# A change to a kernel

A Trainium2 kernel in raw Bass. Each change is traced through the code before it is run; then its result is given, and at the end why.

## The inputs

The reference program's inputs, by name, type and shape:

~~~text
x: float32 [8, 256, 256]
itok_B_6_14: int32 [8]
condB_dt: float32 [8]
L0_cond_ln_g: float32 [256]
L0_cond_ln_b: float32 [256]
L0_cond_subj_emb: float32 [32, 64]
L0_cond_hyp_w1: float32 [64, 128]
L0_cond_hyp_b1: float32 [128]
L0_cond_hyp_w2: float32 [128, 128]
L0_cond_hyp_b2: float32 [128]
L0_cond_sty_w1: float32 [128, 64]
L0_cond_sty_b1: float32 [64]
L0_cond_sty_w2: float32 [64, 512]
L0_cond_sty_b2: float32 [512]
L0_cond_router_w: float32 [256, 8]
L0_cond_exp_w1: float32 [8, 256, 1024]
L0_cond_exp_b1: float32 [8, 1024]
L0_cond_exp_w2: float32 [8, 1024, 256]
L0_cond_exp_b2: float32 [8, 256]
L1_cond_A_grid: float32 [2, 256, 256]
L1_cond_B_grid: float32 [3, 256, 256]
~~~

## The kernel

This version passes the check below. Parts that the changes do not touch are left out, as marked.

~~~python
from contextlib import ExitStack
import numpy as np
import concourse.bass as bass
from concourse import mybir
ALU = mybir.AluOpType
ACT = mybir.ActivationFunctionType
F32 = mybir.dt.float32
F32R = mybir.dt.float32r
BF16 = mybir.dt.bfloat16
I32 = mybir.dt.int32
AX_X = mybir.AxisListType.X
P = 128
NB, T, D = 8, 256, 256
N = NB * T
NJ = N // P
KD = D // P
E, FF, TOPK = 8, 1024, 2
S_SUB, SE, SH = 32, 64, 128
FB = FF // P
ST = 256
TB = ST // P
NS = N * TOPK // ST + E - 1
NC = NS * TB
BANKS = FB // 2
EMPTY = 8192.0
C_IDENT = 0
C_BEFORE = C_IDENT + P
C_EXPERT = C_BEFORE + P
C_SLOT = C_EXPERT + NJ * E
C_COL = C_SLOT + NS * E
C_ROW = C_COL + NC
C_JC = C_ROW + P
C_PART = C_JC + TOPK * NJ
C_D1 = C_PART + 2
C_D2 = C_D1 + KD * T
C_EDGE = C_D2 + KD * T
C_ALL = C_EDGE + 32
def stencil(n):
    d1, d2 = np.zeros((n, n)), np.zeros((n, n))
    for i in range(1, n - 1):
        d1[i, i - 1], d1[i, i + 1] = -0.5, 0.5
        d2[i, i - 1], d2[i, i], d2[i, i + 1] = 1, -2, 1
    d1[0, :3] = [-1.5, 2, -0.5]
    d1[-1, -3:] = [0.5, -2, 1.5]
    d2[0, :4] = [2, -5, 4, -1]
    d2[-1, -4:] = [-1, 4, -5, 2]
    return d1, d2
def constants():
# ... lines 49 to 52 left out
    c[:, C_EXPERT:C_EXPERT + NJ * E] = np.tile(np.arange(E), NJ)
# ... lines 54 to 66 left out
SMALL = {}
# ... lines 68 to 72 left out
SMALL_ALL = sum(v[1] for v in SMALL.values())
def pack(inputs):
    out = np.zeros((P, SMALL_ALL), np.float32)
    for name, (rows, cols, at) in SMALL.items():
        a = np.asarray(inputs["L0_cond_" + name])
        if name == "router_w":
            a = a.reshape(KD, P, E).transpose(1, 0, 2)
        elif a.ndim == 1 and cols > 1:
            a = a.reshape(cols, P).T
        out[:rows, at:at + cols] = a.reshape(rows, cols)
    return out
def moe_then_stencil(nc, x, ids, dt, exp_w1, exp_b1, exp_w2, exp_b2, a_grid, b_grid, small, consts, out):
    h_rows = nc.dram_tensor("h_rows", (N, D), F32, kind="Internal").ap()
    y_rows = nc.dram_tensor("y_rows", (TOPK * N, D), F32, kind="Internal").ap()
    ctx = ExitStack()
    with ctx:
        def sb(name, shape, dt_=F32):
            return ctx.enter_context(nc.sbuf_tensor(name, shape, dt_))
        def sem(name):
            return ctx.enter_context(nc.semaphore(name))
        banks = [ctx.enter_context(nc.psum_tensor(f"bank{i}", [P, 512], F32)) for i in range(8)]
        x_sb = sb("x_sb", [P, NJ, D])
        cst = sb("cst", [P, C_ALL])
# ... lines 96 to 102 left out
        b2_all = sb("b2_all", [P, E, D])
        b1_all = sb("b1_all", [P, E, FB])
        grid = sb("grid", [P, 5, KD, D])
        gr = sb("gr", [P, 3, KD * D])
        dt_b = sb("dt_b", [P, NB])
        with ExitStack() as phase:
            def own(name, shape, dt_=F32):
                return phase.enter_context(nc.sbuf_tensor(name, shape, dt_))
# ... lines 111 to 121 left out
        w1_raw = [raw_a[:, i, :] for i in range(2)]
        w2_raw = [raw_b[:, i, :] for i in range(2)]
        with ExitStack() as phase:
            def own(name, shape, dt_=F32):
                return phase.enter_context(nc.sbuf_tensor(name, shape, dt_))
# ... lines 127 to 196 left out
        def part(name):
            rows, cols, at = SMALL[name]
            return small_sb[0:rows, at:at + cols]
# ... lines 200 to 203 left out
        with ExitStack() as phase:
            def own(name, shape, dt_=F32):
                return phase.enter_context(nc.sbuf_tensor(name, shape, dt_))
            Y1, Y2, FV, F0, PA, PB, CC, U1, U2, PP, PQ, PR, SM, TT, OUT = (
                [own(f"{n}_{par}", [P, 4 * D])[:, :] for par in range(2)]
                for n in ("t_y1", "t_y2", "t_f", "t_f0", "t_a0f", "t_b2f", "t_d1b2f", "t_u1", "t_b0f", "t_pf",
                          "t_qf", "t_b1f", "t_cols", "t_new", "t_out"))
            edge_w = own("edge_w", [P, 2, KD, 8])
            edge_t = own("edge_t", [P, KD, 8])
            edge_p = own("edge_p", [P, 2, 2, 4, 2, 4])
        x_in = [sem(f"x_in{i}") for i in range(4)]
        cst_in = sem("cst_in")
        sty_in = sem("sty_in")
        exp_in = sem("exp_in")
        grid_in = sem("grid_in")
        chain = sem("chain")
        half_set = sem("half_set")
        var1_ok = sem("var1_ok")
        rs1_ok = sem("rs1_ok")
        z_ok = sem("z_ok")
        fwd_t = sem("fwd_t")
        pre_ok = sem("pre_ok")
        var2_ok = sem("var2_ok")
        rs2_ok = sem("rs2_ok")
        ht_ok = sem("ht_ok")
        logits_ok = sem("logits_ok")
        back_t = sem("back_t")
        htok_ok = sem("htok_ok")
        hrows_out = sem("hrows_out")
        sty_pe = sem("sty_pe")
        sty_act = sem("sty_act")
        sty_dve = sem("sty_dve")
# ... lines 236 to 240 left out
        ohrow_ok = sem("ohrow_ok")
        perm_mm = sem("perm_mm")
        e_ok = sem("e_ok")
        w1_in = [sem(f"w1_in{i}") for i in range(2)]
        w2_in = [sem(f"w2_in{i}") for i in range(2)]
        w1_hi, w1_lo, w2_hi, w2_lo = sem("w1_hi"), sem("w1_lo"), sem("w2_hi"), sem("w2_lo")
        h_hi, h_lo = sem("h_hi"), sem("h_lo")
        b1_ok = sem("b1_ok")
        l1_done, relu_ok, hid_hi, hid_lo, l2_done = (sem("l1_done"), sem("relu_ok"), sem("hid_hi"),
                                                     sem("hid_lo"), sem("l2_done"))
        pool_go = sem("pool_go")
        tr_done, y_ok = sem("tr_done"), sem("y_ok")
        src_ok, dst_ok = sem("src_ok"), sem("dst_ok")
# ... lines 254 to 268 left out
        NPAIR = NB // 2
        LOOP = range(1, (NS - 1) // 2)
        assert NS % 2 == 1
        @block.sync
        def _(sp):
            for i in range(4):
                sp.dma_start(x_sb[:, 4 * i:4 * i + 4, :], x_tok[:, 4 * i:4 * i + 4, :]).then_inc(x_in[i], 16)
            for b in range(NB):
                sp.wait_ge(htok_ok, b + 1)
                sp.dma_start(h_rows_tok[:, 2 * b:2 * b + 2, :], h_tok[:, 2 * b:2 * b + 2, :]).then_inc(hrows_out, 16)
            def weights(s, par, ring):
                e = sp.value_load(e_idx[0:1, bass.DynSlice(s, 1)], min_val=0, max_val=E - 1)
                if ring:
                    sp.wait_ge(w1_hi, s - 1)
                    sp.wait_ge(w1_lo, s - 1)
                sp.dma_start(w1_raw[par].rearrange("p (k f) -> p k f", k=KD),
                             w1_of[:, bass.DynSlice(e, 1), :, :].rearrange("p e k f -> p (e k) f")
                             ).then_inc(w1_in[par], 16)
                if ring:
                    sp.wait_ge(w2_hi, s - 1)
                    sp.wait_ge(w2_lo, s - 1)
                sp.dma_start(w2_raw[par], w2_of[:, bass.DynSlice(e, 1), :].rearrange("p e n -> p (e n)")
                             ).then_inc(w2_in[par], 16)
            sp.wait_ge(e_ok, 1)
            sp.wait_ge(back_t, NB)
            weights(0, 0, False)
            weights(1, 1, False)
            with sp.Fori(1, LOOP.stop) as m:
                for par in range(2):
                    weights(2 * m + par, par, True)
            weights(NS - 1, 0, True)
            sp.wait_ge(l2_done, NS)
            for par in range(2):
                sp.wait_ge(y_out[par], 32 * ((NS + 1 - par) // 2))
            for g in range(NPAIR):
                if g >= 2:
                    sp.wait_ge(t_f, g - 1)
                for c, buf in enumerate((Y1, Y2)):
                    sp.dma_start(buf[g % 2].rearrange("p (j d) -> p j d", j=4),
                                 y_rows_tok[c, :, 4 * g:4 * g + 4, :]).then_inc(y_in[g % 2], 16)
            for g in range(NPAIR):
                sp.wait_ge(t_relu, g + 1)
                sp.dma_start(out_tok[:, 4 * g:4 * g + 4, :],
                             OUT[g % 2].rearrange("p (j d) -> p j d", j=4)).then_inc(out_dma[g % 2], 16)
            for par in range(2):
                sp.wait_ge(out_dma[par], 16 * (NPAIR // 2))
            sp.wait_ge(hrows_out, 16 * NB)
        @block.scalar
        def _(act):
            def load(dst, src, s):
                act.dma_start(dst, src).then_inc(s, 16)
            load(cst[:, :], consts, cst_in)
            load(small_sb[:, :], small, sty_in)
            load(id_i[:, :], ids.rearrange("(a b) -> a b", a=1).partition_broadcast(S_SUB), sty_in)
            load(b1_all[:, :, :], exp_b1.rearrange("e (p b) -> p e b", b=FB), exp_in)
            load(b2_all[:, :, :], exp_b2.rearrange("(a e) d -> a e d", a=1).partition_broadcast(P), exp_in)
            load(grid[:, 0:2, :, :], a_grid.rearrange("g (q p) d -> p g q d", p=P), grid_in)
            load(grid[:, 2:5, :, :], b_grid.rearrange("g (q p) d -> p g q d", p=P), grid_in)
            load(dt_b[:, :], dt.rearrange("(a b) -> a b", a=1).partition_broadcast(P), grid_in)
            act.wait_ge(sty_in, 32)
            act.wait_ge(sty_pe, 1)
            act.activation(se_t[:, :], banks[1][0:SE, 0:NB], ACT.Copy).then_inc(sty_act, 1)
            act.wait_ge(sty_pe, 2)
            act.activation(hy1[:, :], banks[1][:, 8:8 + NB], ACT.Relu, bias=hb1[:, 0:1]).then_inc(sty_act, 1)
            act.wait_ge(sty_pe, 3)
            act.activation(hy2[:, :], banks[1][:, 16:16 + NB], ACT.Identity, bias=hb2[:, 0:1]).then_inc(sty_act, 1)
            act.wait_ge(sty_pe, 4)
            act.activation(sy1[:, :], banks[1][0:SH // 2, 24:24 + NB], ACT.Relu,
                           bias=sbi1[:, 0:1]).then_inc(sty_act, 1)
            act.wait_ge(sty_pe, 5)
            for c in range(4):
# ... lines 340 to 342 left out
            act.wait_ge(sty_act, 5)
            act.activation(gabs[:, :, :], sty[:, 0:KD, :], ACT.Abs).then_inc(sty_act, 1)
            act.wait_ge(sty_act, 6)
            act.activation(gexp[:, :, :], gabs[:, :, :], ACT.Exp, scale=-1.0).then_inc(sty_act, 1)
            act.wait_ge(sty_act, 7)
            act.activation(gln[:, :, :], gexp[:, :, :], ACT.Ln, bias=ones8[:, 0:1]).then_inc(sty_act, 1)
            def front(b):
                act.wait_ge(fwd_t, b + 1)
                for k in range(KD):
                    last = act.activation(h_pre[:, k, T * b:T * b + T], banks[4 + b % 2][:, T * k:T * k + T],
                                          ACT.Identity, bias=ln_offset[:, k:k + 1], scale=ln_gain[:, k:k + 1])
                last.then_inc(pre_ok, 1)
            def rows(b):
                act.wait_ge(back_t, b + 1)
                act.activation(h_tok[:, 2 * b:2 * b + 2, :],
                               banks[6 + b % 2][:, :].rearrange("p (j d) -> p j d", j=2),
                               ACT.Copy).then_inc(htok_ok, 1)
            for b in range(NB + 2):
                if b < NB:
                    front(b)
                if b >= 2:
                    rows(b - 2)
            act.wait_ge(gap_ok, 1)
            act.activation(e2[:, :], gap[:, :], ACT.Exp).then_inc(e2_ok, 1)
            def split_w1(s, par, landed, first=False):
                act.wait_ge(w1_in[par], landed)
                if not first:
                    act.wait_ge(l1_done, BANKS * (s - 1))
                act.activation(w_split[:, 0, par, 0, :].rearrange("p (k b f) -> p k b f", k=KD, b=FB),
                               w1_raw[par].rearrange("p (k f b) -> p k b f", k=KD, b=FB),
                               ACT.Copy).then_inc(w1_hi, 1)
            def split_w2(s, par, landed, first=False):
                act.wait_ge(w2_in[par], landed)
                if not first:
                    act.wait_ge(l2_done, s - 1)
                act.activation(w_split[:, 1, par, 0, :], w2_raw[par], ACT.Copy).then_inc(w2_hi, 1)
            def split_h(s, par, first=False):
                act.wait_ge(tr_done, s + 1)
                if not first:
                    act.wait_ge(l1_done, BANKS * (s - 1))
                act.activation(slot_h[:, par, 0, :, :], banks[6][:, :].rearrange("p (k n) -> p k n", k=KD),
                               ACT.Copy).then_inc(h_hi, 1)
            def step(s, par, landed, begin=BANKS, last_slot=False):
                e = act.value_load(e_idx[0:1, bass.DynSlice(s, 1)], min_val=0, max_val=E - 1)
                act.activation(b1_cur[:, par, :],
                               b1_all[:, bass.DynSlice(e, 1), :].rearrange("p e b -> p (e b)"),
                               ACT.Copy).then_inc(b1_ok, 1)
                act.wait_ge(b1_ok, s + 1)
                for bank in range(BANKS):
                    act.wait_ge(l1_done, BANKS * s + bank + 1)
                    if begin > 0 or bank >= 2:
                        act.wait_ge(hid_lo, BANKS * s + bank - 1)
                    for i in range(2):
                        blk = 2 * bank + i
                        last = act.activation(relu[:, bank % 2, i, :], banks[bank][:, ST * i:ST * i + ST],
                                              ACT.Relu, bias=b1_cur[:, par, blk:blk + 1])
                    last.then_inc(relu_ok, 1)
                if not last_slot:
                    split_w1(s + 1, 1 - par, landed + 16 * par, first=begin == 0)
                    split_h(s + 1, 1 - par, first=begin == 0)
                split_w2(s, par, landed, first=begin < 2)
            act.wait_ge(exp_in, 32)
            act.wait_ge(e_ok, 1)
            split_w1(0, 0, 16, first=True)
            split_h(0, 0, first=True)
# ... lines 408 to 419 left out
        def _(pool):
            pool.memset(half[:, :], -0.5).then_inc(half_set, 1)
            pool.wait_ge(half_set, 1)
            for i in range(NB + 2):
                if i < NB:
                    pool.wait_ge(var1_ok, i + 1)
                    pool.tensor_tensor(rs1[:, 2 * i:2 * i + 2], var1[:, 2 * i:2 * i + 2], half[:, 0:2],
                                       ALU.pow).then_inc(rs1_ok, 1)
                if i >= 2:
                    pool.wait_ge(var2_ok, i - 1)
                    pool.tensor_tensor(rs2[:, i - 2, :], var2[:, i - 2, :], half[:, 0:KD],
                                       ALU.pow).then_inc(rs2_ok, 1)
            def gather(s, par, ring):
                pool.wait_ge(src_ok, s + 1)
                if ring:
                    pool.wait_ge(tr_done, s - 1)
                pool.sem_inc(pool_go, 1)
                for t in range(TB):
                    pool.indirect_dma_start(
                        out=gathered[:, par, t, :], out_offset=None, in_=h_rows,
                        in_offset=bass.IndirectOffsetOnAxis(ap=src_cur[:, par, t:t + 1], axis=0),
                    ).then_inc(rows_in[par], 16)
            def scatter(s, par):
                pool.wait_ge(y_ok, s + 1)
                pool.wait_ge(dst_ok, s + 1)
                pool.sem_inc(pool_go, 1)
                for t in range(TB):
                    pool.indirect_dma_start(
                        out=y_rows, out_offset=bass.IndirectOffsetOnAxis(ap=dst_cur[:, par, t:t + 1], axis=0),
                        in_=y_sb[:, par, t, :], in_offset=None, bounds_check=TOPK * N - 1, oob_is_err=False,
                    ).then_inc(y_out[par], 16)
            def high(s, par, ring):
                for bank in range(BANKS):
                    pool.wait_ge(relu_ok, BANKS * s + bank + 1)
                    if ring and bank == 0:
                        pool.wait_ge(l2_done, s - 1)
                    pool.sem_inc(pool_go, 1)
                    pool.tensor_scalar(hid[:, par, 0, 2 * bank:2 * bank + 2, :], relu[:, bank % 2, :, :],
                                       1.0, 0.0, ALU.mult, ALU.add).then_inc(hid_hi, 1)
            pool.wait_ge(hrows_out, 16 * NB)
            gather(0, 0, False)
            gather(1, 1, False)
            for s in range(2):
                gather(s + 2, s, True)
                high(s, s, False)
            with pool.Fori(1, LOOP.stop) as m:
# ... lines 466 to 474 left out
            for g in range(NPAIR):
                f = FV[g % 2].rearrange("p (i n) -> p i n", i=2)
                pool.wait_ge(t_f, g + 1)
                pool.wait_ge(grids_ok, 1)
                if g >= 2:
                    pool.wait_ge(t_sum, g - 1)
                    pool.wait_ge(t_mm, g - 1)
                pool.tensor_tensor(U2[g % 2].rearrange("p (i n) -> p i n", i=2),
                                   grid[:, 2, :, :].rearrange("p (a q) d -> p a (q d)", a=1).broadcast_to([P, 2, 512]),
                                   f, ALU.mult).then_inc(t_u2, 1)
                pool.tensor_tensor(PP[g % 2].rearrange("p (i n) -> p i n", i=2),
                                   gr[:, 0:1, :].broadcast_to([P, 2, 512]), f, ALU.mult).then_inc(t_p, 1)
                pool.tensor_tensor(PQ[g % 2].rearrange("p (i n) -> p i n", i=2),
                                   gr[:, 1:2, :].broadcast_to([P, 2, 512]), f, ALU.mult).then_inc(t_q, 1)
        @block.tensor
        def _(pe):
            pe.wait_ge(sty_in, 32)
            pe.wait_ge(sty_dve, 1)
            pe.matmul(banks[1][0:SE, 0:NB], emb[:, :], oh_s[:, :], start=True, stop=True).then_inc(sty_pe, 1)
            pe.wait_ge(sty_act, 1)
            pe.matmul(banks[1][:, 8:8 + NB], hw1[:, :], se_t[:, :], start=True, stop=True).then_inc(sty_pe, 1)
            pe.wait_ge(sty_act, 2)
            pe.matmul(banks[1][:, 16:16 + NB], hw2[:, :], hy1[:, :], start=True, stop=True).then_inc(sty_pe, 1)
            pe.wait_ge(sty_act, 3)
            pe.matmul(banks[1][0:SH // 2, 24:24 + NB], sw1[:, :], hy2[:, :], start=True, stop=True).then_inc(sty_pe, 1)
            pe.wait_ge(sty_act, 4)
            for c in range(4):
                last = pe.matmul(banks[1][:, 32 + 8 * c:40 + 8 * c], sw2[:, P * c:P * c + P], sy1[:, :],
                                 start=True, stop=True)
            last.then_inc(sty_pe, 1)
            pe.wait_ge(cst_in, 16)
            def forward(b):
                pe.wait_ge(z_ok, b + 1)
                if b >= 2:
                    pe.wait_ge(pre_ok, b - 1)
                for k in range(KD):
                    for q in range(2):
                        last = pe.transpose(banks[4 + b % 2][:, T * k + P * q:T * k + P * q + P],
                                            z[:, (2 * b + q) % 4, P * k:P * k + P], ident)
                last.then_inc(fwd_t, 1)
            def route_and_back(b):
                pe.wait_ge(ht_ok, b + 1)
                for j in range(2 * b, 2 * b + 2):
                    for k in range(KD):
                        last = pe.matmul(banks[0][:, E * j:E * j + E], hT[:, k, P * j:P * j + P], rw_sb[:, k, :],
                                         start=(k == 0), stop=(k == KD - 1))
                last.then_inc(logits_ok, 1)
                if b >= 2:
                    pe.wait_ge(htok_ok, b - 1)
                for q in range(2):
                    for k in range(KD):
                        last = pe.transpose(banks[6 + b % 2][:, D * q + P * k:D * q + P * k + P],
                                            hT[:, k, T * b + P * q:T * b + P * q + P], ident)
                last.then_inc(back_t, 1)
            for i in range(NB + 2):
                if i < NB:
                    forward(i)
                if i >= 2:
                    route_and_back(i - 2)
            pe.wait_ge(m_ok, 1)
            rank = banks[2][:, 0:NJ * E]
            for j in range(NJ):
                pe.matmul(rank[:, E * j:E * j + E], before_bf[:, :], m_bf[:, j, :], start=True, stop=(j == 0))
                for i in range(j):
                    pe.matmul(rank[:, E * j:E * j + E], ones_bf[:, :], m_bf[:, i, :], start=False,
                              stop=(i == j - 1))
            for j in range(NJ):
                last = pe.matmul(banks[3][:, 0:E], ones_bf[:, :], m_bf[:, j, :], start=(j == 0), stop=(j == NJ - 1))
            last.then_inc(rank_ok, 1)
            pe.wait_ge(tok_ok, 1)
            for t in range(TOPK * NJ):
                pe.wait_ge(ohrow_ok, t + 1)
                pe.matmul(banks[1][:, 128:128 + 2 * NC], oh_row[:, t % 4, :],
                          tok[:, t, :, :].rearrange("p a n -> p (a n)"),
                          start=(t == 0), stop=(t == TOPK * NJ - 1)).then_inc(perm_mm, 1)
            def turn(s, par, mr, first=False):
                pe.wait_ge(rows_in[par], mr)
                if not first:
                    pe.wait_ge(h_hi, s)
                    pe.wait_ge(h_lo, s)
                for k in range(KD):
                    for t in range(TB):
                        last = pe.transpose(banks[6][:, ST * k + P * t:ST * k + P * t + P],
                                            gathered[:, par, t, P * k:P * k + P], ident)
                last.then_inc(tr_done, 1)
            PARTS = ((0, 0), (0, 1), (1, 0))
            def layer1(s, par, first=False):
                pe.wait_ge(w1_hi, s + 1)
                pe.wait_ge(w1_lo, s + 1)
                pe.wait_ge(h_hi, s + 1)
                pe.wait_ge(h_lo, s + 1)
# ... lines 566 to 579 left out
            def layer2(s, par, ring):
                pe.wait_ge(w2_hi, s + 1)
                pe.wait_ge(w2_lo, s + 1)
                pe.wait_ge(hid_lo, BANKS * (s + 1))
                if ring:
                    pe.wait_ge(y_ok, s - 1)
                for t in range(TB):
                    n = 0
                    for blk in range(FB):
                        for w, h in PARTS:
                            last = pe.matmul(banks[4 + par][:, D * t:D * t + D],
                                             hid[:, par, h, blk, P * t:P * t + P],
                                             w_split[:, 1, par, w, D * blk:D * blk + D],
                                             start=(n == 0), stop=(n == 3 * FB - 1))
                            n += 1
                last.then_inc(l2_done, 1)
# ... lines 596 to 628 left out
        def _(dve):
            steps = [0]
            def link(ins):
                steps[0] += 1
                ins.then_inc(chain, 1)
                dve.wait_ge(chain, steps[0])
            dve.memset(ones_bf[:, :], 1.0)
            link(dve.memset(ones8[:, :], 1.0))
            dve.wait_ge(cst_in, 16)
            dve.tensor_copy(before_bf[:, :], cst[:, C_BEFORE:C_BEFORE + P])
            link(dve.tensor_copy(row_bf[:, :], cst[:, C_ROW:C_ROW + P]))
            dve.wait_ge(sty_in, 32)
            link(dve.tensor_copy(id_f[:, :], id_i[:, :]))
            dve.tensor_scalar(oh_s[:, :], id_f[:, :], cst[0:S_SUB, C_PART:C_PART + 1], None,
                              ALU.is_equal).then_inc(sty_dve, 1)
            def stats(b):
                if b % 2 == 0:
                    dve.wait_ge(x_in[b // 2], 16)
                for j in range(2 * b, 2 * b + 2):
                    last = dve.bn_stats(st1[:, j, :], x_sb[:, j, :])
                link(last)
                for j in range(2 * b, 2 * b + 2):
                    last = dve.bn_aggr(mv1[:, j, :], st1[:, j, :])
                link(last)
                dve.tensor_scalar(var1[:, 2 * b:2 * b + 2], mv1[:, 2 * b:2 * b + 2, 1], 1e-5, None,
                                  ALU.add).then_inc(var1_ok, 1)
            def normed(b):
                dve.wait_ge(rs1_ok, b + 1)
                if b >= 2:
                    dve.wait_ge(fwd_t, b - 1)
                for j in range(2 * b, 2 * b + 2):
                    last = dve.tensor_scalar(z[:, j % 4, :], x_sb[:, j, :], mv1[:, j, 0:1], rs1[:, j:j + 1],
                                             ALU.subtract, ALU.mult)
                last.then_inc(z_ok, 1)
            def time_stats(b):
                dve.wait_ge(pre_ok, b + 1)
                for k in range(KD):
                    last = dve.bn_stats(st2[:, b, k, :], h_pre[:, k, T * b:T * b + T])
                link(last)
                for k in range(KD):
                    last = dve.bn_aggr(mv2[:, b, k, :], st2[:, b, k, :])
                link(last)
                dve.tensor_scalar(var2[:, b, :], mv2[:, b, :, 1], 1e-8, None, ALU.add).then_inc(var2_ok, 1)
            def styled(b):
                dve.wait_ge(rs2_ok, b + 1)
                link(dve.tensor_tensor(aff_a[:, b, :], rs2[:, b, :], gam[:, :, b], ALU.mult))
                link(dve.tensor_tensor(aff_m[:, b, :], mv2[:, b, :, 0], aff_a[:, b, :], ALU.mult))
                link(dve.tensor_tensor(aff_b[:, b, :], sty[:, KD:2 * KD, b], aff_m[:, b, :], ALU.subtract))
                for k in range(KD):
                    last = dve.tensor_scalar(hT[:, k, T * b:T * b + T], h_pre[:, k, T * b:T * b + T],
                                             aff_a[:, b, k:k + 1], aff_b[:, b, k:k + 1], ALU.mult, ALU.add)
                last.then_inc(ht_ok, 1)
            for i in range(NB + 3):
                if i < NB:
                    stats(i)
                if 1 <= i < NB + 1:
                    normed(i - 1)
                if i == 2:
                    dve.wait_ge(sty_act, 8)
                    link(dve.tensor_scalar(grelu[:, :, :], sty[:, 0:KD, :], 0.0, None, ALU.max))
                    link(dve.tensor_tensor(gsum[:, :, :], grelu[:, :, :], gln[:, :, :], ALU.add))
                    link(dve.tensor_scalar(gam[:, :, :], gsum[:, :, :], 1e-8, None, ALU.add))
                if 2 <= i < NB + 2:
                    time_stats(i - 2)
                if i >= 3:
                    styled(i - 3)
            dve.wait_ge(logits_ok, NB)
            link(dve.tensor_copy(lg[:, :, :], banks[0][:, 0:NJ * E].rearrange("p (j e) -> p j e", e=E)))
            expert = cst[:, C_EXPERT:C_EXPERT + NJ * E].rearrange("p (j e) -> p j e", e=E)
            def spread(v):
                return v.rearrange("p (j a) -> p j a", a=1).broadcast_to([P, NJ, E])
            for c, src in enumerate((lg, lg2)):
# ... lines 701 to 707 left out
                if c == 0:
                    link(dve.scalar_tensor_tensor(out=lg2[:, :, :], in0=oh[:, 0, :, :], scalar=-3e38,
                                                  in1=lg[:, :, :], op0=ALU.mult, op1=ALU.add))
            dve.tensor_tensor(gap[:, :], mx[:, 1, :], mx[:, 0, :], ALU.subtract).then_inc(gap_ok, 1)
            dve.tensor_tensor(m_bf[:, :, :], oh[:, 0, :, :], oh[:, 1, :, :], ALU.add).then_inc(m_ok, 1)
            dve.wait_ge(e2_ok, 1)
            link(dve.tensor_scalar(den[:, :], e2[:, :], 1.0, None, ALU.add))
# ... lines 715 to 725 left out
            link(dve.tensor_reduce(e_sum[:, :], e_cmp[:, :, :], AX_X, ALU.add))
            dve.tensor_scalar(e_idx[:, :], e_sum[:, :], -1.0, None, ALU.add).then_inc(e_ok, 1)
            link(dve.tensor_scalar(base[:, :], t_off[:, :], float(ST), None, ALU.mult))
            link(dve.tensor_tensor(pos[:, :, :], banks[2][:, 0:NJ * E].rearrange("p (j e) -> p j e", e=E),
# ... lines 730 to 744 left out
            dve.tensor_tensor(
                tok[:, :, 1, :], oh_col[:, :, :],
                cst[:, C_JC:C_JC + TOPK * NJ].rearrange("p (t a) -> p t a", a=1).broadcast_to([P, TOPK * NJ, NC]),
                ALU.mult).then_inc(tok_ok, 1)
            for t in range(TOPK * NJ):
                if t >= 4:
                    dve.wait_ge(perm_mm, t - 3)
                dve.tensor_scalar(oh_row[:, t % 4, :], row_bf[:, :], low_f[:, t:t + 1], None,
                                  ALU.is_equal).then_inc(ohrow_ok, 1)
            dve.wait_ge(perm_mm, TOPK * NJ)
            parts = banks[1][:, 128:128 + 2 * NC]
# ... lines 756 to 764 left out
            def source(s, par, ring):
                if ring is not None:
                    dve.wait_ge(rows_in[par], ring)
                dve.tensor_copy(src_cur[:, par, :], src_i[:, bass.DynSlice(TB * s, TB)]).then_inc(src_ok, 1)
            def low_w1(s, par):
                dve.wait_ge(w1_hi, s + 1)
                dve.tensor_tensor(w_split[:, 0, par, 1, :].rearrange("p (k b f) -> p (k b) f", k=KD, b=FB)
                                  .rearrange("p (k b) f -> p k b f", k=KD),
                                  w1_raw[par].rearrange("p (k f b) -> p k b f", k=KD, b=FB),
                                  w_split[:, 0, par, 0, :].rearrange("p (k b f) -> p k b f", k=KD, b=FB).bitcast(F32),
                                  ALU.subtract).then_inc(w1_lo, 1)
            def low_w2(s, par):
                dve.wait_ge(w2_hi, s + 1)
                dve.tensor_tensor(w_split[:, 1, par, 1, :], w2_raw[par], w_split[:, 1, par, 0, :].bitcast(F32),
                                  ALU.subtract).then_inc(w2_lo, 1)
            def low_h(s, par):
                dve.wait_ge(h_hi, s + 1)
                dve.tensor_tensor(slot_h[:, par, 1, :, :], banks[6][:, :].rearrange("p (k n) -> p k n", k=KD),
                                  slot_h[:, par, 0, :, :].bitcast(F32), ALU.subtract).then_inc(h_lo, 1)
            def low_hid(s, par):
                for bank in range(BANKS):
                    dve.wait_ge(hid_hi, BANKS * s + bank + 1)
                    dve.tensor_tensor(hid[:, par, 1, 2 * bank:2 * bank + 2, :], relu[:, bank % 2, :, :],
                                      hid[:, par, 0, 2 * bank:2 * bank + 2, :].bitcast(F32),
                                      ALU.subtract).then_inc(hid_lo, 1)
            def finish(s, par, ring):
                e = dve.value_load(e_idx[0:1, bass.DynSlice(s, 1)], min_val=0, max_val=E - 1)
                if ring is not None:
                    dve.wait_ge(y_out[par], ring)
                dve.tensor_copy(dst_cur[:, par, :], dst_i[:, bass.DynSlice(TB * s, TB)]).then_inc(dst_ok, 1)
                dve.wait_ge(l2_done, s + 1)
                dve.tensor_tensor(y_sb[:, par, :, :], banks[4 + par][:, :].rearrange("p (t d) -> p t d", t=TB),
                                  b2_all[:, bass.DynSlice(e, 1), :].broadcast_to([P, TB, D]),
                                  ALU.add).then_inc(y_ok, 1)
            source(0, 0, None)
            source(1, 1, None)
            low_w1(0, 0)
            low_h(0, 0)
            dve.wait_ge(exp_in, 32)
            def dve_step(s, par, gathered_by, scattered_by, first=False):
                source(s + 2, par, gathered_by)
                if not first:
                    finish(s - 2, par, scattered_by)
                low_hid(s, par)
                low_w1(s + 1, 1 - par)
                low_h(s + 1, 1 - par)
                low_w2(s, par)
            for s in range(4):
                dve_step(s, s % 2, 32 * (s // 2) + 32, None, first=s < 2)
            with dve.Fori(2, LOOP.stop) as m:
                for par in range(2):
                    dve_step(2 * m + par, par, 32 * m + 32, 32 * m - 32)
            last_round = (NS - 1) // 2
            finish(NS - 3, 0, 32 * (last_round - 1))
            low_hid(NS - 1, 0)
            low_w2(NS - 1, 0)
            finish(NS - 2, 1, 32 * (last_round - 1))
            finish(NS - 1, 0, 32 * last_round)
            dve.wait_ge(grid_in, 48)
            A0, A1, B0, B1, B2 = (grid[:, n, :, :].rearrange("p q d -> p (q d)") for n in range(5))
            dve.tensor_tensor(gr[:, 0, :], B1, A1, ALU.subtract)
            dve.tensor_tensor(gr[:, 1, :], B1, A1, ALU.add)
            link(dve.tensor_scalar(gr[:, 2, :], B2, 0.5, None, ALU.mult))
            dve.tensor_scalar(gr[:, 0:2, :], gr[:, 0:2, :], 0.5, None, ALU.mult).then_inc(grids_ok, 1)
            ew = cst[:, C_EDGE:C_EDGE + 24].rearrange("p (n c) -> p n c", n=3)
            def edge_cols(v):
                return v[:, :, 0:4], v[:, :, D - 4:D]
# ... lines 832 to 856 left out
            def wide(v):
                return v.rearrange("p (i n) -> p i n", i=2)
            def over(v):
                return v.rearrange("p (a n) -> p a n", a=1).broadcast_to([P, 2, 512])
            def rows_of(v):
                return v.rearrange("p (r d) -> p r d", d=D)
            def products(g):
# ... lines 864 to 878 left out
                link(dve.tensor_reduce(cv[:, :, 0:D:D - 1], edge_p[:, par, 1, :, :, :], AX_X, ALU.add))
                dve.tensor_tensor(u1, CC[par], a, ALU.subtract).then_inc(t_u1, 1)
            def column_terms(g):
                par = g % 2
                dve.wait_ge(t_q, g + 1)
                sv, pv, qv = rows_of(SM[par]), rows_of(PP[par]), rows_of(PQ[par])
                link(dve.tensor_tensor(sv[:, :, 1:D - 1], pv[:, :, 2:D], qv[:, :, 0:D - 2], ALU.add))
                link(dve.tensor_tensor(sv[:, :, 1:D - 1], sv[:, :, 1:D - 1], rows_of(PR[par])[:, :, 1:D - 1],
                                       ALU.subtract))
                dve.tensor_reduce(sv[:, :, 0:D:D - 1], edge_p[:, par, 0, :, :, :], AX_X, ALU.add).then_inc(t_sum, 1)
                dve.wait_ge(t_sum, g + 1)
            def update(g):
# ... lines 891 to 914 left out
_INS = ['x', 'itok_B_6_14', 'condB_dt', 'L0_cond_exp_w1', 'L0_cond_exp_b1', 'L0_cond_exp_w2', 'L0_cond_exp_b2',
        'L1_cond_A_grid', 'L1_cond_B_grid']
def kernel(**inputs):
# ... lines 918 to 922 left out
    for name, a in {**given, "small": pack(inputs), "constants": constants()}.items():
        arrays[f"in_{name}_dram"] = a
        args.append(nc.dram_tensor(f"in_{name}_dram", a.shape, mybir.dt.from_np(a.dtype), kind="ExternalInput").ap())
    args.append(nc.dram_tensor("out_0_dram", (NB, T, D), F32, kind="ExternalOutput").ap())
# ... lines 927 to 930 left out
~~~

## The check

Each version is built for the chip and then run in the instruction-level simulator with its race detector on. The run must end, and the outputs must be finite and agree with the reference within bounds. A version can fail by a data race, a semaphore race, a deadlock, NaN or inf, wrong values, a read of memory that it has not written, or a refusal by the build. The simulator fills memory that was never written with NaN and refuses most reads of bytes that still belong to an earlier tile.

## Change 1, to the kernel above

~~~diff
--- before.py
+++ after.py
@@ -31,10 +31,11 @@
 C_ROW = C_COL + NC
 C_JC = C_ROW + P
 C_PART = C_JC + TOPK * NJ
-C_D1 = C_PART + 2
+C_FRONT = C_PART + 2
+C_D1 = C_FRONT
 C_D2 = C_D1 + KD * T
 C_EDGE = C_D2 + KD * T
-C_ALL = C_EDGE + 32
+C_ALL = C_EDGE + 24
 def stencil(n):
     d1, d2 = np.zeros((n, n)), np.zeros((n, n))
     for i in range(1, n - 1):
@@ -212,7 +213,7 @@
             edge_t = own("edge_t", [P, KD, 8])
             edge_p = own("edge_p", [P, 2, 2, 4, 2, 4])
         x_in = [sem(f"x_in{i}") for i in range(4)]
-        cst_in = sem("cst_in")
+        ident_in, cst_in = sem("ident_in"), sem("cst_in")
         sty_in = sem("sty_in")
         exp_in = sem("exp_in")
         grid_in = sem("grid_in")
@@ -225,7 +226,7 @@
         pre_ok = sem("pre_ok")
         var2_ok = sem("var2_ok")
         rs2_ok = sem("rs2_ok")
-        ht_ok = sem("ht_ok")
+        aff_ok, ht_ok = sem("aff_ok"), sem("ht_ok")
         logits_ok = sem("logits_ok")
         back_t = sem("back_t")
         htok_ok = sem("htok_ok")
@@ -317,14 +318,10 @@
         def _(act):
             def load(dst, src, s):
                 act.dma_start(dst, src).then_inc(s, 16)
-            load(cst[:, :], consts, cst_in)
+            load(cst[:, 0:P], consts[:, 0:P], ident_in)
             load(small_sb[:, :], small, sty_in)
             load(id_i[:, :], ids.rearrange("(a b) -> a b", a=1).partition_broadcast(S_SUB), sty_in)
-            load(b1_all[:, :, :], exp_b1.rearrange("e (p b) -> p e b", b=FB), exp_in)
-            load(b2_all[:, :, :], exp_b2.rearrange("(a e) d -> a e d", a=1).partition_broadcast(P), exp_in)
-            load(grid[:, 0:2, :, :], a_grid.rearrange("g (q p) d -> p g q d", p=P), grid_in)
-            load(grid[:, 2:5, :, :], b_grid.rearrange("g (q p) d -> p g q d", p=P), grid_in)
-            load(dt_b[:, :], dt.rearrange("(a b) -> a b", a=1).partition_broadcast(P), grid_in)
+            load(cst[:, P:C_FRONT], consts[:, P:C_FRONT], cst_in)
             act.wait_ge(sty_in, 32)
             act.wait_ge(sty_pe, 1)
             act.activation(se_t[:, :], banks[1][0:SE, 0:NB], ACT.Copy).then_inc(sty_act, 1)
@@ -352,16 +349,31 @@
                     last = act.activation(h_pre[:, k, T * b:T * b + T], banks[4 + b % 2][:, T * k:T * k + T],
                                           ACT.Identity, bias=ln_offset[:, k:k + 1], scale=ln_gain[:, k:k + 1])
                 last.then_inc(pre_ok, 1)
+            def styled(b):
+                act.wait_ge(aff_ok, b + 1)
+                for k in range(KD):
+                    last = act.activation(hT[:, k, T * b:T * b + T], h_pre[:, k, T * b:T * b + T], ACT.Identity,
+                                          bias=aff_b[:, b, k:k + 1], scale=aff_a[:, b, k:k + 1])
+                last.then_inc(ht_ok, 1)
             def rows(b):
                 act.wait_ge(back_t, b + 1)
                 act.activation(h_tok[:, 2 * b:2 * b + 2, :],
                                banks[6 + b % 2][:, :].rearrange("p (j d) -> p j d", j=2),
                                ACT.Copy).then_inc(htok_ok, 1)
-            for b in range(NB + 2):
-                if b < NB:
-                    front(b)
-                if b >= 2:
-                    rows(b - 2)
+            for i in range(NB + 3):
+                if i < NB:
+                    front(i)
+                if 2 <= i < NB + 2:
+                    styled(i - 2)
+                if i >= 3:
+                    rows(i - 3)
+                if i == 4:
+                    load(cst[:, C_FRONT:C_ALL], consts[:, C_FRONT:C_ALL], grid_in)
+                    load(b1_all[:, :, :], exp_b1.rearrange("e (p b) -> p e b", b=FB), exp_in)
+                    load(b2_all[:, :, :], exp_b2.rearrange("(a e) d -> a e d", a=1).partition_broadcast(P), exp_in)
+                    load(grid[:, 0:2, :, :], a_grid.rearrange("g (q p) d -> p g q d", p=P), grid_in)
+                    load(grid[:, 2:5, :, :], b_grid.rearrange("g (q p) d -> p g q d", p=P), grid_in)
+                    load(dt_b[:, :], dt.rearrange("(a b) -> a b", a=1).partition_broadcast(P), grid_in)
             act.wait_ge(gap_ok, 1)
             act.activation(e2[:, :], gap[:, :], ACT.Exp).then_inc(e2_ok, 1)
             def split_w1(s, par, landed, first=False):
@@ -388,6 +400,8 @@
                                b1_all[:, bass.DynSlice(e, 1), :].rearrange("p e b -> p (e b)"),
                                ACT.Copy).then_inc(b1_ok, 1)
                 act.wait_ge(b1_ok, s + 1)
+                if not last_slot:
+                    split_w1(s + 1, 1 - par, landed + 16 * par, first=begin == 0)
                 for bank in range(BANKS):
                     act.wait_ge(l1_done, BANKS * s + bank + 1)
                     if begin > 0 or bank >= 2:
@@ -398,7 +412,6 @@
                                               ACT.Relu, bias=b1_cur[:, par, blk:blk + 1])
                     last.then_inc(relu_ok, 1)
                 if not last_slot:
-                    split_w1(s + 1, 1 - par, landed + 16 * par, first=begin == 0)
                     split_h(s + 1, 1 - par, first=begin == 0)
                 split_w2(s, par, landed, first=begin < 2)
             act.wait_ge(exp_in, 32)
@@ -456,6 +469,11 @@
                     pool.sem_inc(pool_go, 1)
                     pool.tensor_scalar(hid[:, par, 0, 2 * bank:2 * bank + 2, :], relu[:, bank % 2, :, :],
                                        1.0, 0.0, ALU.mult, ALU.add).then_inc(hid_hi, 1)
+            pool.wait_ge(w1_hi, 1)
+            pool.tensor_tensor(w_split[:, 0, 0, 1, :].rearrange("p (k b f) -> p k b f", k=KD, b=FB),
+                               w1_raw[0].rearrange("p (k f b) -> p k b f", k=KD, b=FB),
+                               w_split[:, 0, 0, 0, :].rearrange("p (k b f) -> p k b f", k=KD, b=FB).bitcast(F32),
+                               ALU.subtract).then_inc(w1_lo, 1)
             pool.wait_ge(hrows_out, 16 * NB)
             gather(0, 0, False)
             gather(1, 1, False)
@@ -502,7 +520,7 @@
                 last = pe.matmul(banks[1][:, 32 + 8 * c:40 + 8 * c], sw2[:, P * c:P * c + P], sy1[:, :],
                                  start=True, stop=True)
             last.then_inc(sty_pe, 1)
-            pe.wait_ge(cst_in, 16)
+            pe.wait_ge(ident_in, 16)
             def forward(b):
                 pe.wait_ge(z_ok, b + 1)
                 if b >= 2:
@@ -533,11 +551,10 @@
                     route_and_back(i - 2)
             pe.wait_ge(m_ok, 1)
             rank = banks[2][:, 0:NJ * E]
-            for j in range(NJ):
-                pe.matmul(rank[:, E * j:E * j + E], before_bf[:, :], m_bf[:, j, :], start=True, stop=(j == 0))
-                for i in range(j):
-                    pe.matmul(rank[:, E * j:E * j + E], ones_bf[:, :], m_bf[:, i, :], start=False,
-                              stop=(i == j - 1))
+            pe.matmul(rank, before_bf[:, :], m_bf[:, :, :].rearrange("p j e -> p (j e)"), start=True, stop=False)
+            for d in range(1, NJ):
+                pe.matmul(rank[:, E * d:NJ * E], ones_bf[:, :],
+                          m_bf[:, 0:NJ - d, :].rearrange("p j e -> p (j e)"), start=False, stop=(d == NJ - 1))
             for j in range(NJ):
                 last = pe.matmul(banks[3][:, 0:E], ones_bf[:, :], m_bf[:, j, :], start=(j == 0), stop=(j == NJ - 1))
             last.then_inc(rank_ok, 1)
@@ -586,7 +603,7 @@
                 for t in range(TB):
                     n = 0
                     for blk in range(FB):
-                        for w, h in PARTS:
+                        for h, w in PARTS:
                             last = pe.matmul(banks[4 + par][:, D * t:D * t + D],
                                              hid[:, par, h, blk, P * t:P * t + P],
                                              w_split[:, 1, par, w, D * blk:D * blk + D],
@@ -632,66 +649,65 @@
                 steps[0] += 1
                 ins.then_inc(chain, 1)
                 dve.wait_ge(chain, steps[0])
-            dve.memset(ones_bf[:, :], 1.0)
             link(dve.memset(ones8[:, :], 1.0))
-            dve.wait_ge(cst_in, 16)
-            dve.tensor_copy(before_bf[:, :], cst[:, C_BEFORE:C_BEFORE + P])
-            link(dve.tensor_copy(row_bf[:, :], cst[:, C_ROW:C_ROW + P]))
-            dve.wait_ge(sty_in, 32)
-            link(dve.tensor_copy(id_f[:, :], id_i[:, :]))
-            dve.tensor_scalar(oh_s[:, :], id_f[:, :], cst[0:S_SUB, C_PART:C_PART + 1], None,
-                              ALU.is_equal).then_inc(sty_dve, 1)
-            def stats(b):
-                if b % 2 == 0:
-                    dve.wait_ge(x_in[b // 2], 16)
-                for j in range(2 * b, 2 * b + 2):
-                    last = dve.bn_stats(st1[:, j, :], x_sb[:, j, :])
+            def front(i):
+                chan, aff = i - 2, i - 3
+                do_tok, do_chan, do_aff = i < NB, 0 <= chan < NB, aff >= 0
+                if do_tok:
+                    if i % 2 == 0:
+                        dve.wait_ge(x_in[i // 2], 16)
+                    for j in range(2 * i, 2 * i + 2):
+                        last = dve.bn_stats(st1[:, j, :], x_sb[:, j, :])
+                if do_aff:
+                    dve.wait_ge(rs2_ok, aff + 1)
+                    last = dve.tensor_tensor(aff_a[:, aff, :], rs2[:, aff, :], gam[:, :, aff], ALU.mult)
+                if do_chan:
+                    dve.wait_ge(pre_ok, chan + 1)
+                    for k in range(KD):
+                        last = dve.bn_stats(st2[:, chan, k, :], h_pre[:, k, T * chan:T * chan + T])
                 link(last)
-                for j in range(2 * b, 2 * b + 2):
-                    last = dve.bn_aggr(mv1[:, j, :], st1[:, j, :])
+                if do_tok:
+                    for j in range(2 * i, 2 * i + 2):
+                        last = dve.bn_aggr(mv1[:, j, :], st1[:, j, :])
+                if do_aff:
+                    last = dve.tensor_tensor(aff_m[:, aff, :], mv2[:, aff, :, 0], aff_a[:, aff, :], ALU.mult)
+                if do_chan:
+                    for k in range(KD):
+                        last = dve.bn_aggr(mv2[:, chan, k, :], st2[:, chan, k, :])
                 link(last)
-                dve.tensor_scalar(var1[:, 2 * b:2 * b + 2], mv1[:, 2 * b:2 * b + 2, 1], 1e-5, None,
-                                  ALU.add).then_inc(var1_ok, 1)
-            def normed(b):
-                dve.wait_ge(rs1_ok, b + 1)
-                if b >= 2:
-                    dve.wait_ge(fwd_t, b - 1)
-                for j in range(2 * b, 2 * b + 2):
-                    last = dve.tensor_scalar(z[:, j % 4, :], x_sb[:, j, :], mv1[:, j, 0:1], rs1[:, j:j + 1],
-                                             ALU.subtract, ALU.mult)
-                last.then_inc(z_ok, 1)
-            def time_stats(b):
-                dve.wait_ge(pre_ok, b + 1)
-                for k in range(KD):
-                    last = dve.bn_stats(st2[:, b, k, :], h_pre[:, k, T * b:T * b + T])
-                link(last)
-                for k in range(KD):
-                    last = dve.bn_aggr(mv2[:, b, k, :], st2[:, b, k, :])
-                link(last)
-                dve.tensor_scalar(var2[:, b, :], mv2[:, b, :, 1], 1e-8, None, ALU.add).then_inc(var2_ok, 1)
-            def styled(b):
-                dve.wait_ge(rs2_ok, b + 1)
-                link(dve.tensor_tensor(aff_a[:, b, :], rs2[:, b, :], gam[:, :, b], ALU.mult))
-                link(dve.tensor_tensor(aff_m[:, b, :], mv2[:, b, :, 0], aff_a[:, b, :], ALU.mult))
-                link(dve.tensor_tensor(aff_b[:, b, :], sty[:, KD:2 * KD, b], aff_m[:, b, :], ALU.subtract))
-                for k in range(KD):
-                    last = dve.tensor_scalar(hT[:, k, T * b:T * b + T], h_pre[:, k, T * b:T * b + T],
-                                             aff_a[:, b, k:k + 1], aff_b[:, b, k:k + 1], ALU.mult, ALU.add)
-                last.then_inc(ht_ok, 1)
+                if do_tok:
+                    dve.tensor_scalar(var1[:, 2 * i:2 * i + 2], mv1[:, 2 * i:2 * i + 2, 1], 1e-5, None,
+                                      ALU.add).then_inc(var1_ok, 1)
+                if do_chan:
+                    dve.tensor_scalar(var2[:, chan, :], mv2[:, chan, :, 1], 1e-8, None, ALU.add).then_inc(var2_ok, 1)
+                if do_aff:
+                    dve.tensor_tensor(aff_b[:, aff, :], sty[:, KD:2 * KD, aff], aff_m[:, aff, :],
+                                      ALU.subtract).then_inc(aff_ok, 1)
+                b = i - 1
+                if 0 <= b < NB:
+                    dve.wait_ge(rs1_ok, b + 1)
+                    if b >= 2:
+                        dve.wait_ge(fwd_t, b - 1)
+                    for j in range(2 * b, 2 * b + 2):
+                        last = dve.tensor_scalar(z[:, j % 4, :], x_sb[:, j, :], mv1[:, j, 0:1], rs1[:, j:j + 1],
+                                                 ALU.subtract, ALU.mult)
+                    last.then_inc(z_ok, 1)
             for i in range(NB + 3):
-                if i < NB:
-                    stats(i)
-                if 1 <= i < NB + 1:
-                    normed(i - 1)
-                if i == 2:
+                if i == 1:
+                    dve.wait_ge(sty_in, 32)
+                    dve.wait_ge(cst_in, 16)
+                    link(dve.tensor_copy(id_f[:, :], id_i[:, :]))
+                    dve.tensor_scalar(oh_s[:, :], id_f[:, :], cst[0:S_SUB, C_PART:C_PART + 1], None,
+                                      ALU.is_equal).then_inc(sty_dve, 1)
+                if i == 3:
                     dve.wait_ge(sty_act, 8)
                     link(dve.tensor_scalar(grelu[:, :, :], sty[:, 0:KD, :], 0.0, None, ALU.max))
                     link(dve.tensor_tensor(gsum[:, :, :], grelu[:, :, :], gln[:, :, :], ALU.add))
                     link(dve.tensor_scalar(gam[:, :, :], gsum[:, :, :], 1e-8, None, ALU.add))
-                if 2 <= i < NB + 2:
-                    time_stats(i - 2)
-                if i >= 3:
-                    styled(i - 3)
+                    dve.memset(ones_bf[:, :], 1.0)
+                    dve.tensor_copy(before_bf[:, :], cst[:, C_BEFORE:C_BEFORE + P])
+                    dve.tensor_copy(row_bf[:, :], cst[:, C_ROW:C_ROW + P])
+                front(i)
             dve.wait_ge(logits_ok, NB)
             link(dve.tensor_copy(lg[:, :, :], banks[0][:, 0:NJ * E].rearrange("p (j e) -> p j e", e=E)))
             expert = cst[:, C_EXPERT:C_EXPERT + NJ * E].rearrange("p (j e) -> p j e", e=E)
@@ -798,15 +814,14 @@
                                   ALU.add).then_inc(y_ok, 1)
             source(0, 0, None)
             source(1, 1, None)
-            low_w1(0, 0)
             low_h(0, 0)
             dve.wait_ge(exp_in, 32)
             def dve_step(s, par, gathered_by, scattered_by, first=False):
                 source(s + 2, par, gathered_by)
                 if not first:
                     finish(s - 2, par, scattered_by)
+                low_w1(s + 1, 1 - par)
                 low_hid(s, par)
-                low_w1(s + 1, 1 - par)
                 low_h(s + 1, 1 - par)
                 low_w2(s, par)
             for s in range(4):
@@ -820,7 +835,7 @@
             low_w2(NS - 1, 0)
             finish(NS - 2, 1, 32 * (last_round - 1))
             finish(NS - 1, 0, 32 * last_round)
-            dve.wait_ge(grid_in, 48)
+            dve.wait_ge(grid_in, 64)
             A0, A1, B0, B1, B2 = (grid[:, n, :, :].rearrange("p q d -> p (q d)") for n in range(5))
             dve.tensor_tensor(gr[:, 0, :], B1, A1, ALU.subtract)
             dve.tensor_tensor(gr[:, 1, :], B1, A1, ALU.add)
~~~

### Trace

1. The hunks, in order.
 - Constants: `C_FRONT` equals `C_PART + 2`; `C_D1` keeps its value; `C_ALL` loses 8 columns.
 - Semaphores `ident_in` and `aff_ok` are new.
 - Act loads: `cst` arrives in three pieces (`ident_in`, `cst_in`, `grid_in`). The `b1_all`, `b2_all`, `grid` and `dt_b` loads move to `i == 4`.
 - Act gains `styled`, writing `hT` from `h_pre`; `rows` runs one trip later.
 - `step`: `split_w1(s + 1)` moves ahead of the relu loop.
 - Pool: a `tensor_tensor` writes `w_split[:, 0, 0, 1, :]` and increments `w1_lo`.
 - PE: waits on `ident_in`; the rank matmuls in `banks[2]` are regrouped; layer2 unpacks `h, w`.
 - DVE: `front(i)` merges four functions; the style start moves to `i == 1` and gamma to `i == 3`.
 - DVE: `low_w1(0, 0)` goes, `low_w1(s + 1)` precedes `low_hid`, and the grid wait becomes 64.

2. Do the constant pieces cover every read? `[0,128)` is the identity, and PE waits `ident_in` 16 before its first transpose. `[128,C_FRONT)` holds BEFORE through PART; DVE waits `cst_in` 16 at `i == 1`, before `oh_s`, `before_bf`, `row_bf` and `expert`. D1, D2 and EDGE arrive under `grid_in`. Four loads use it, so 64 is the full total. `ew` takes 24 columns, exactly up to the new `C_ALL`. The PE reads of D1/D2 and the body of `constants` are left out; the printed t_f consumers lie downstream of DVE's wait for 64, but the PE lines cannot be confirmed.

3. Does the front pipeline stall? DVE `i=0` emits var1_ok 1. At `i=1`, sty_dve 1 frees the PE and Act style chain, var1_ok reaches 2, and z_ok 1 follows rs1_ok 1. At `i=2`, pre_ok 1 is needed; Act supplies it in `front(0)` after its style work, whose inputs are ready. DVE then emits var1_ok 3, var2_ok 1 and z_ok 2. Pool's trip 2 needs var1_ok 3 and var2_ok 1, and gives rs2_ok 1. At `i=3`, DVE needs sty_act 8, rs2_ok 1 and pre_ok 2, then emits aff_ok 1 and z_ok 3. Act's trip 2 runs `front(2)` on fwd_t 3, then `styled(0)` on aff_ok 1. PE's trip 2 does `forward(2)` first, then waits ht_ok 1. No cycle appears.

4. A middle trip: PE `i=4` runs `forward(4)`, then `route_and_back(2)`, which needs ht_ok 3 and htok_ok 1. Act gives htok_ok 1 in `rows(0)` at its trip 3, and ht_ok 3 in trip 4 after `front(4)`. The last: DVE `i=9` gives var2_ok 8; Pool trip 9 gives rs2_ok 8; DVE `i=10` gives aff_ok 8. But Act's `styled(7)` sits at its trip 9 and `rows(7)` at trip 10, after PE's `route_and_back(7)`. All terminate.

5. Are the operands in `front` visible? `aff_a` is followed by `link(last)`, then `aff_m`, then `link(last)`, then `aff_b`. bn_stats, bn_aggr and var are separated by the same links. `h_pre` is written and read by Act, yet the path pre_ok, DVE stats, aff_ok lies between. The bias and scale are `[P,1]`, legal for ScalarE. `ones_bf`, `before_bf` and `row_bf` are written at `i == 3`; later links and `m_ok` precede their readers.

6. Is the rank sum the same? The first matmul covers 128 columns. For d=1, columns 8..127 receive m[0:15]; for d=15, columns 120..127 receive m[0]. Column j thus gets m[j-1] through m[0]. One start over one bank suffices: the Trainium skill's PSUM page says a matmul without first_mm adds where the bit is set, and that last_mm has no effect. The layer2 pairs remain (h0,w0), (h0,w1), (h1,w0).

7. Can early `split_w1(s + 1)` overwrite weights in use? It waits `l1_done` at `BANKS * s`, so layer1(s-1), the previous reader of that parity, is done. DVE's `low_w1(s + 1)` waits `w1_hi` s+2, behind that same point. On SP, weights(2) needs w1_hi 1 and w1_lo 1, and its w2 part needs w2_hi 1 and w2_lo 1 from step 0. Weights(3) needs two of each for w1. No cycle follows.

8. The new Pool instruction reads `w1_raw[0]` and the high part after `w1_hi` 1, which Act gives after w1_in. Both operands and the output are in SBUF with three free dims, and subtract is elementwise. The output bytes were formerly written later, by DVE. Whether they share space with routing buffers depends on left-out lines.

9. `w1_lo` now has two producers: Pool for slot 0, DVE for slots 1 onward. Can DVE's increment meet a wait meant for Pool's? The waits are PE's `pe.wait_ge(w1_lo, s + 1)` with s=0, and SP's `sp.wait_ge(w1_lo, s - 1)` with s=2; both want 1. DVE's first is `low_w1(1, 1)`, in `dve_step(0)`.

10. What comes before it? DVE waits h_hi 1 in `low_h(0, 0)`, rows_in[0] at 32 in `source(2, ...)`, exp_in and w1_hi 2. Act gives w1_hi 2 at the start of step(0), after `split_h(0)` on tr_done 1. None of these waits is on `w1_lo`. In the old order `low_hid(0)` came first, which needed relu and l1_done, hence PE's own w1_lo wait. That barrier is gone.

11. Does rows_in[0] at 32 close it? The gather DMAs are issued by Pool after the `tensor_tensor`, with `wait_ge(hrows_out)`, `wait_ge(src_ok)` and `sem_inc(pool_go)` between. None waits for the tensor_tensor to complete. The Trainium skill's GPSIMD page says consecutive Pool instructions are not a barrier between the Q7 cores: a core starts the next while others still write, and it tells the author to put a wait on the producer's completion semaphore between them. Completion needs all eight cores, whereas descriptors come from a pair of cores. So the gather's completion does not prove that the subtract completed.

12. The consequence: w1_lo can reach 1 from DVE's slot-1 subtract while Pool's is unfinished. PE would then read `w_split[:, 0, 0, 1, :]` early, and SP could reload `w1_raw[0]` under Pool's read. In simulated time the Pool subtract probably finishes well before the gathered rows land, so the numbers would likely be right; only a detector that counts Pool issue as completion would accept it.

13. Weighing: deadlock, arithmetic and load coverage close on the printed lines. The open place is the shared counter `w1_lo`, a wait for 1 that either engine's increment can meet. It is met before any data consequence, so a semaphore race is the forecast. A pass remains possible if in-order Pool execution is credited as ordering the gather after the subtract.

Verdict before the run: it fails with a semaphore race (chance of passing: 46 in 100).

### Result

The version failed with a semaphore race.

~~~text
SemaphoreRace: DVE (I-2080) increments semaphore 140:w1_lo from 1 to 2 and is not ordered after SP (I-2600)'s wait for it >= 1, which can be met by Pool (I-606) (incremented it to 1) and also by this update: on hardware the wait may pass after either.
~~~

## Trying a fix

Steps 9 to 12 found it: Pool's slot-0 subtract raises `w1_lo` to 1, DVE's `low_w1(1, 1)` raises it to 2, and SP's wait for 1 in `weights(2)` can pass after either. DVE must first wait for Pool's increment.

~~~diff
--- before.py
+++ after.py
@@ -816,4 +816,5 @@
             source(1, 1, None)
             low_h(0, 0)
+            dve.wait_ge(w1_lo, 1)
             dve.wait_ge(exp_in, 32)
             def dve_step(s, par, gathered_by, scattered_by, first=False):
~~~

Every DVE increment of `w1_lo` now follows Pool's, so the waits of SP and PE for 1 prove that the Pool subtract is complete. No count changes. Pool needs only `w1_hi` 1, which Act gives without DVE's first step, so no cycle arises. The remaining risks are faults hidden so far: the regrouped rank accumulation, left-out waits, and buffers that may share space with Pool's output. Chance of passing: 82 in 100.

The patched version passed the check.

The run confirms that ordering DVE's increments after Pool's closes the race; the patched version was not run on a chip. It cures the fault and keeps the early `low_w1`. It also makes `source(2, ...)` wait for the subtract too, which a wait just before the first `low_w1` would avoid. The forecast's "Pool needs only `w1_hi` 1" omits the earlier `pool.wait_ge(var2_ok, i - 1)`, which DVE's `front` has already met.

## Why change 1 failed

For a wait for at least a count, an increment that the wait did not count is safe when it is ordered after the wait, or after the increments that the wait counted. In change 1 DVE's increment to 2 was ordered neither after SP's wait for 1 nor after the completion of Pool's subtract, which makes the increment that this wait counts. Before the change DVE made every increment of `w1_lo` in order, and `low_hid(0)` also held the second one back behind PE's own wait.

On a chip an early pass would let SP reload `w1_raw[0]`, or PE read the low half, under Pool's subtract. The GPSIMD page allows lagging Q7 cores, but whether one lags past the gather is not run.

The trace in hindsight. Steps 9 to 11 decided it, and they hold.

The result settles the doubt left in step 13: the checker did not credit Pool's issue order as ordering the subtract before the DVE increment. The passing run of the patched version shows that no other fault stood behind this one in the check, so the rank matmuls of step 6 and the load coverage of step 2 raised nothing there. Step 10 leans on left-out lines for Act's first `step` call, step 8 for the sharing of buffers, and step 2 for PE's reads of D1 and D2. The guess in step 12 that the numbers would likely be right was not tested on the failing version.

To carry over. When one increment of a counting semaphore moves to another engine, check for each wait on it whether the remaining engine's next increment is ordered after that wait or after the moved producer's completion, and not just after its issue. Also look for a reordering in the same change that removes the wait which used to separate them.
